# Layer-3 dense products rewritten as seven block products with weight pieces streamed through an SBUF ring, plus half-graph matmuls and a new PSUM split

A Trainium2 kernel in Tile, reviewed for correctness before it was run.

## The reference

~~~python
import numpy as np
import jax
import jax.numpy as jnp
def _softmax(x, axis=-1):
    return jax.nn.softmax(x, axis=axis)
def _gelu(x):
    return jax.nn.gelu(x, approximate=True)
def _silu(x):
    return jax.nn.silu(x)
def _sigmoid(x):
    return jax.nn.sigmoid(x)
def _layernorm(x, axis=-1, eps=1e-5):
    m = jnp.mean(x, axis=axis, keepdims=True)
    v = jnp.var(x, axis=axis, keepdims=True)
    return (x - m) / jnp.sqrt(v + eps)
def _scatter_add(tgt, idx, src, axis=0):
    return tgt.at[idx].add(src)
def _segment_sum(src, seg, n):
    return jax.ops.segment_sum(src, seg, n)
kernel_name = 'mk_adj_resnorm_d4_adj_512_accaa0'
def setup_inputs(seed: int = 0):
    np.random.seed(seed)
    _w = jnp.asarray
    def _rec_inputs():
        import jax
        import jax.numpy as jnp
        _gk = jax.random.key(seed)
        x = 7.22e-05 + 1 * jax.random.normal(jax.random.fold_in(_gk, 1), (128, 64, 512), jnp.float32)
        _a = jax.random.bernoulli(jax.random.fold_in(_gk, 2), 0.125, (128, 64, 64))
        _a = jnp.logical_or(_a, jnp.swapaxes(_a, -1, -2))
        _a = jnp.logical_or(_a, jnp.eye(64, dtype=bool))
        _af = _a.astype(jnp.float32)
        _af = _af * jax.random.uniform(jax.random.fold_in(_gk, 3), (128, 64, 64), jnp.float32, 0.05, 1)
        adj = _af
        _nm = jnp.ones((128, 64), dtype=bool)
        nodemask = jnp.where(_nm, 1.0, 0.0).astype(jnp.float32)
        return x, adj, nodemask
    x, adj, nodemask = _rec_inputs()
    def _L0_gnn_setup():
        import jax, jax.numpy as jnp
        import numpy as np
        B, N, D_IN, D_OUT = (4, 4096, 512, 512)
        key = jax.random.key(seed)
        k1, k2, k3, k4 = jax.random.split(key, 4)
        x = jax.random.normal(k1, (B, N, D_IN), dtype=jnp.float32)
        A_shape = jax.random.uniform(k2, (B, N, N), dtype=jnp.float32)
        w = jax.random.normal(k3, (D_IN, D_OUT), dtype=jnp.float32)
        a = jax.random.normal(k4, (D_OUT,), dtype=jnp.float32)
        return {'x': x, 'A_shape': A_shape, 'w': w, 'a': a}
    _L0_gnn_all = _L0_gnn_setup()
    _L0_gnn_in = {k: v for k, v in _L0_gnn_all.items() if k in ('w', 'a', )}
    del _L0_gnn_all
    def _L1_gnn_setup():
        import jax, jax.numpy as jnp
        import numpy as np
        B, N, D = (8, 2048, 512)
        key = jax.random.key(seed)
        ks = jax.random.split(key, 8)
        scale = 0.5 / np.sqrt(D)
        x = jax.random.normal(ks[0], (B, N, D), dtype=jnp.float32)
        adj = jax.random.uniform(ks[1], (B, N, N), dtype=jnp.float32)
        Wq_w = jax.random.normal(ks[2], (D, D), dtype=jnp.float32) * scale
        Wk_w = jax.random.normal(ks[3], (D, D), dtype=jnp.float32) * scale
        Wv_w = jax.random.normal(ks[4], (D, D), dtype=jnp.float32) * scale
        Wq_b = jnp.zeros((D,), dtype=jnp.float32)
        Wk_b = jnp.zeros((D,), dtype=jnp.float32)
        Wv_b = jnp.zeros((D,), dtype=jnp.float32)
        return {'x': x, 'adj': adj, 'Wq_w': Wq_w, 'Wq_b': Wq_b, 'Wk_w': Wk_w, 'Wk_b': Wk_b, 'Wv_w': Wv_w, 'Wv_b': Wv_b}
    _L1_gnn_all = _L1_gnn_setup()
    _L1_gnn_in = {k: v for k, v in _L1_gnn_all.items() if k in ('Wq_w', 'Wq_b', 'Wk_w', 'Wk_b', 'Wv_w', 'Wv_b', )}
    del _L1_gnn_all
    def _L2_gnn_setup():
        import jax, jax.numpy as jnp
        import numpy as np
        B, N, IN_DIM, ATT_DIM = (2, 8192, 512, 512)
        key = jax.random.key(seed)
        k1, k2, k3, k4 = jax.random.split(key, 4)
        X = jax.random.normal(k1, (B, N, IN_DIM), dtype=jnp.float32)
        adj = jax.random.uniform(k2, (B, N, N), dtype=jnp.float32)
        mask = jnp.ones((B, N), dtype=jnp.float32)
        Wqk = jax.random.normal(k3, (IN_DIM, 2 * ATT_DIM), dtype=jnp.float32) / np.sqrt(IN_DIM)
        Wv = jax.random.normal(k4, (IN_DIM, IN_DIM), dtype=jnp.float32) / np.sqrt(IN_DIM)
        return {'X': X, 'adj': adj, 'mask': mask, 'Wqk': Wqk, 'Wv': Wv}
    _L2_gnn_all = _L2_gnn_setup()
    _L2_gnn_in = {k: v for k, v in _L2_gnn_all.items() if k in ('Wqk', 'Wv', )}
    del _L2_gnn_all
    def _L3_gnn_setup():
        import jax, jax.numpy as jnp
        import numpy as np
        EPS_LN = 1e-05
        def hypergraph_conv(x, adj, W, b):
            N, C, _ = adj.shape
            H = (adj != 0).astype(x.dtype)
            w = adj.reshape(N, -1)[:, :C]
            xw = jnp.einsum('ncd,hd->nch', x, W)
            Dn = jnp.einsum('nce,ne->nc', H, w)
            Dn = jnp.where(Dn > 0, 1.0 / Dn, 0.0)
            Be = H.sum(axis=1)
            Be = jnp.where(Be > 0, 1.0 / Be, 0.0)
            m = Be[:, :, None] * jnp.einsum('nce,nch->neh', H, xw)
            out = Dn[:, :, None] * jnp.einsum('nce,neh->nch', H, m)
            return out + b
        def layer_norm(x, g, b):
            mu = jnp.mean(x, axis=-1, keepdims=True)
            var = jnp.var(x, axis=-1, keepdims=True)
            return (x - mu) * jax.lax.rsqrt(var + EPS_LN) * g + b
        key = jax.random.key(seed)
        ks = jax.random.split(key, 4)
        N, C, Din, Dh, Dout = (16, 1024, 512, 1024, 512)
        x = jax.random.normal(ks[0], (N, C, Din), dtype=jnp.float32)
        adj = jax.random.uniform(ks[1], (N, C, C), dtype=jnp.float32, minval=0.1, maxval=1.0)
        W1 = jax.random.normal(ks[2], (Dh, Din), dtype=jnp.float32) * (1.0 / np.sqrt(Din))
        b1 = jnp.zeros((Dh,), dtype=jnp.float32)
        gamma = jnp.ones((Dh,), dtype=jnp.float32)
        beta = jnp.zeros((Dh,), dtype=jnp.float32)
        W2 = jax.random.normal(ks[3], (Dout, Dh), dtype=jnp.float32) * (1.0 / np.sqrt(Dh))
        b2 = jnp.zeros((Dout,), dtype=jnp.float32)
        return {'x': x, 'adj': adj, 'W1': W1, 'b1': b1, 'gamma': gamma, 'beta': beta, 'W2': W2, 'b2': b2}
    _L3_gnn_all = _L3_gnn_setup()
    _L3_gnn_in = {k: v for k, v in _L3_gnn_all.items() if k in ('W1', 'b1', 'gamma', 'beta', 'W2', 'b2', )}
    del _L3_gnn_all
    return {
        "x": x,
        "adj": adj,
        "nodemask": nodemask,
        "L0_gnn_w": _L0_gnn_in["w"],
        "L0_gnn_a": _L0_gnn_in["a"],
        "L1_gnn_Wq_w": _L1_gnn_in["Wq_w"],
        "L1_gnn_Wq_b": _L1_gnn_in["Wq_b"],
        "L1_gnn_Wk_w": _L1_gnn_in["Wk_w"],
        "L1_gnn_Wk_b": _L1_gnn_in["Wk_b"],
        "L1_gnn_Wv_w": _L1_gnn_in["Wv_w"],
        "L1_gnn_Wv_b": _L1_gnn_in["Wv_b"],
        "L2_gnn_Wqk": _L2_gnn_in["Wqk"],
        "L2_gnn_Wv": _L2_gnn_in["Wv"],
        "L3_gnn_W1": _L3_gnn_in["W1"],
        "L3_gnn_b1": _L3_gnn_in["b1"],
        "L3_gnn_gamma": _L3_gnn_in["gamma"],
        "L3_gnn_beta": _L3_gnn_in["beta"],
        "L3_gnn_W2": _L3_gnn_in["W2"],
        "L3_gnn_b2": _L3_gnn_in["b2"],
    }
def reference(x, adj, nodemask, L0_gnn_w, L0_gnn_a, L1_gnn_Wq_w, L1_gnn_Wq_b, L1_gnn_Wk_w, L1_gnn_Wk_b, L1_gnn_Wv_w, L1_gnn_Wv_b, L2_gnn_Wqk, L2_gnn_Wv, L3_gnn_W1, L3_gnn_b1, L3_gnn_gamma, L3_gnn_beta, L3_gnn_W2, L3_gnn_b2):
    import jax
    import jax.numpy as jnp
    def _L0_gnn_ref(x, A_shape, w, a):
        import jax, jax.numpy as jnp
        import numpy as np
        B, N, D_IN, D_OUT = (4, 4096, 512, 512)
        y = x @ w
        s = y @ a
        A = s[..., :, None] + s[..., None, :]
        A = jnp.tanh(A / 8.0) * 8.0
        A = jnp.where(A >= 0, A, 0.1 * A)
        A = jnp.exp(A) * A_shape
        A = A / jnp.sum(A, axis=-1, keepdims=True)
        A = A * jnp.sum(A_shape, axis=-1, keepdims=True)
        out = A @ x @ w
        return out
    def _L1_gnn_ref(x, adj, Wq_w, Wq_b, Wk_w, Wk_b, Wv_w, Wv_b):
        import jax, jax.numpy as jnp
        import numpy as np
        B, N, D = (8, 2048, 512)
        query = jnp.einsum('bnd,od->bno', x, Wq_w) + Wq_b
        keyt = jnp.einsum('bnd,od->bno', x, Wk_w) + Wk_b
        value = jnp.einsum('bnd,od->bno', x, Wv_w) + Wv_b
        weight = jnp.einsum('bqd,bkd->bqk', query, keyt)
        weight = adj * jnp.exp(weight)
        weight = weight / jnp.sum(weight, axis=2, keepdims=True)
        return jnp.einsum('bqk,bkd->bqd', weight, value)
    def _L2_gnn_ref(X, adj, mask, Wqk, Wv):
        import jax, jax.numpy as jnp
        import numpy as np
        B, N, IN_DIM, ATT_DIM = (2, 8192, 512, 512)
        qk = X @ Wqk
        q, k = jnp.split(qk, 2, axis=-1)
        v = X @ Wv
        att_dim = q.shape[-1]
        inv_scale = 1.0 / jnp.sqrt(jnp.float32(att_dim))
        k_m = k * mask[:, :, None]
        agg = jnp.einsum('bij,bjd->bid', adj, k_m)
        w = inv_scale * mask * jnp.einsum('bid,bid->bi', q, agg)
        L = jax.nn.softmax(w, axis=1)[:, :, None] * v
        return L
    def _L3_gnn_ref(x, adj, W1, b1, gamma, beta, W2, b2):
        import jax, jax.numpy as jnp
        import numpy as np
        EPS_LN = 1e-05
        def hypergraph_conv(x, adj, W, b):
            N, C, _ = adj.shape
            H = (adj != 0).astype(x.dtype)
            w = adj.reshape(N, -1)[:, :C]
            xw = jnp.einsum('ncd,hd->nch', x, W)
            Dn = jnp.einsum('nce,ne->nc', H, w)
            Dn = jnp.where(Dn > 0, 1.0 / Dn, 0.0)
            Be = H.sum(axis=1)
            Be = jnp.where(Be > 0, 1.0 / Be, 0.0)
            m = Be[:, :, None] * jnp.einsum('nce,nch->neh', H, xw)
            out = Dn[:, :, None] * jnp.einsum('nce,neh->nch', H, m)
            return out + b
        def layer_norm(x, g, b):
            mu = jnp.mean(x, axis=-1, keepdims=True)
            var = jnp.var(x, axis=-1, keepdims=True)
            return (x - mu) * jax.lax.rsqrt(var + EPS_LN) * g + b
        h = jax.nn.relu(hypergraph_conv(x, adj, W1, b1))
        h = layer_norm(h, gamma, beta)
        y = hypergraph_conv(h, adj, W2, b2)
        return y + x
    x = _layernorm(x + _L0_gnn_ref(x, adj, L0_gnn_w, L0_gnn_a), axis=-1)
    x = _layernorm(x + _L1_gnn_ref(x, adj, L1_gnn_Wq_w, L1_gnn_Wq_b, L1_gnn_Wk_w, L1_gnn_Wk_b, L1_gnn_Wv_w, L1_gnn_Wv_b), axis=-1)
    x = _layernorm(x + _L2_gnn_ref(x, adj, nodemask, L2_gnn_Wqk, L2_gnn_Wv), axis=-1)
    x = _layernorm(x + _L3_gnn_ref(x, adj, L3_gnn_W1, L3_gnn_b1, L3_gnn_gamma, L3_gnn_beta, L3_gnn_W2, L3_gnn_b2), axis=-1)
    return x
~~~

## The kernel before

This version passed the check below.

~~~python
from collections import deque
from contextlib import ExitStack
import concourse.bass as bass
import concourse.tile as tile
from concourse import mybir
from concourse.bass import ts
from concourse.masks import make_identity
from concourse._compat import with_exitstack
FP = mybir.dt.float32
AF = mybir.ActivationFunctionType
ALU = mybir.AluOpType
AX = mybir.AxisListType
P = 128
B, N, D, DH = 128, 64, 512, 1024
T = B * N // P
GT = 2
NG = T // GT
CT = 8
GC = CT // GT
KC = D // P
KH = DH // P
IN_FLIGHT = 4
EPS = 1e-5
TINY = 1.1754944e-38
SCALE = float(D) ** -0.5
@with_exitstack
def kernel_body(
    ctx: ExitStack,
    tc: tile.TileContext,
    x,
    adjT,
    mask,
    w0,
    a0,
    wq1,
    wk1,
    wv1,
    bq1,
    bk1,
    bv1,
    wqk2,
    wv2,
    w3a,
    b3a,
    gamma,
    beta,
    w3b,
    b3b,
    out,
):
    nc = tc.nc
    cpool = ctx.enter_context(tc.tile_pool(name="const", bufs=1))
    xpool = ctx.enter_context(tc.tile_pool(name="xpool", bufs=IN_FLIGHT + 1))
    chunks = ctx.enter_context(tc.tile_pool(name="chunks", bufs=3))
    scratch = ctx.enter_context(tc.tile_pool(name="scratch", bufs=1))
    stage = ctx.enter_context(tc.tile_pool(name="stage", bufs=2))
    work = ctx.enter_context(tc.tile_pool(name="work", bufs=3))
    small = ctx.enter_context(tc.tile_pool(name="small", bufs=2 * IN_FLIGHT))
    ps_mm = ctx.enter_context(tc.tile_pool(name="ps_mm", bufs=4, space=bass.MemoryType.PSUM))
    ps_tr = ctx.enter_context(tc.tile_pool(name="ps_tr", bufs=2, space=bass.MemoryType.PSUM))
    ps_sm = ctx.enter_context(tc.tile_pool(name="ps_sm", bufs=2, space=bass.MemoryType.PSUM))
    ident = cpool.tile([P, P], FP, name="ident")
    make_identity(nc, ident)
    ones = cpool.tile([P, 1], FP, name="ones")
    nc.vector.memset(ones, 1.0)
    mhalf = cpool.tile([P, GT], FP, name="mhalf")
    nc.vector.memset(mhalf, -0.5)
    halves = ((slice(0, N), slice(0, N)), (slice(N, P), slice(N, P)))
    same = cpool.tile([P, P], FP, name="same")
    nc.vector.memset(same, 0.0)
    for rows, cols in halves:
        nc.vector.memset(same[rows, cols], 1.0)
    eye = cpool.tile([P, N], FP, name="eye")
    nc.vector.tensor_add(eye, ident[:, :N], ident[:, N:])
    def diagonals(name, n):
        made = []
        for i in range(n):
            t_ = cpool.tile([P, GT, P], FP, name=f"{name}{i}")
            nc.gpsimd.memset(t_, 0.0)
            made.append(t_)
        turn = [0]
        def take():
            turn[0] += 1
            return made[turn[0] % n]
        return take
    next_e = diagonals("e_bd", 3)
    next_h = diagonals("h_bd", 2)
    next_g = diagonals("g_bd", 3)
    x_g = x.rearrange("(g t p) d -> g p t d", t=GT, p=P)
    out_g = out.rearrange("(g t p) d -> g p t d", t=GT, p=P)
    xs, adjs, prepared = {}, {}, {}
    def load(g):
        xs[g] = xpool.tile([P, GT, D], FP, name="x")
        nc.sync.dma_start(out=xs[g], in_=x_g[g])
    def load_adj(c):
        adjs[c] = chunks.tile([P, CT, N], FP, name="adj")
        nc.sync.dma_start(out=adjs[c].rearrange("p t i -> p (t i)"), in_=adjT[:, ts(c, CT * N)])
    def bcast(vec, n, name):
        t_ = cpool.tile([P, n], FP, name=name)
        nc.gpsimd.dma_start(out=t_, in_=bass.AP(tensor=vec.tensor, offset=vec.offset, ap=[[0, P], [1, n]]))
        return t_
    def column(vec, n, name):
        t_ = cpool.tile([P, n], FP, name=name)
        nc.gpsimd.dma_start(out=t_, in_=bass.AP(tensor=vec.tensor, offset=vec.offset, ap=[[1, P], [P, n]]))
        return t_
    def weights(w, rows, cols, name, pool=None):
        t_ = (pool or cpool).tile([P, rows // P, cols], FP, name=name)
        nc.gpsimd.dma_start(out=t_, in_=w.rearrange("(c p) o -> p c o", p=P))
        return t_
    load_adj(0)
    load(0)
    w0_sb = weights(w0, D, D, "w0_sb")
    a0_b = work.tile([P, D], FP, name="junk")
    nc.gpsimd.dma_start(out=a0_b, in_=bass.AP(tensor=a0.tensor, offset=a0.offset, ap=[[0, P], [1, D]]))
    mask_c = cpool.tile([P, T], FP, name="mask_c")
    nc.gpsimd.dma_start(out=mask_c, in_=mask)
    wk1_sb = weights(wk1, D, D, "h", stage)
    wq1_sb = weights(wq1, D, D, "h", stage)
    bq_c = cpool.tile([P, KC], FP, name="bq_c")
    nc.gpsimd.dma_start(out=bq_c, in_=bq1)
    bk_c = cpool.tile([P, KC], FP, name="bk_c")
    nc.gpsimd.dma_start(out=bk_c, in_=bk1)
    wv1_sb = weights(wv1, D, D, "wv1_sb")
    bv1_b = bcast(bv1, D, "bv1_b")
    wqk_g = wqk2.rearrange("(h c p) o -> h p c o", h=2, p=P)
    wv2_sb = weights(wv2, D, D, "wv2_sb")
    w3a_sb = weights(w3a, D, DH, "w3a_sb")
    b3a_b = bcast(b3a, DH, "b3a_b")
    gamma_c = column(gamma, KH, "gamma_c")
    beta_c = column(beta, KH, "beta_c")
    w3b_sb = weights(w3b, DH, D, "w3b_sb")
    b3b_b = bcast(b3b, D, "b3b_b")
    u0_b = cpool.tile([P, D], FP, name="u0_b")
    m1_sb = cpool.tile([P, KC, D], FP, name="m1_sb")
    m2_sb = cpool.tile([P, KC, D], FP, name="m2_sb")
    r1_c = cpool.tile([P, KC], FP, name="r1_c")
    u1_b = cpool.tile([P, D], FP, name="u1_b")
    c1_c = cpool.tile([P, 1], FP, name="c1_c")
    bw_b = cpool.tile([P, D], FP, name="bw_b")
    def gram(dst, left, right):
        for c in range(KC):
            ps = ps_mm.tile([P, D], FP, name="mm")
            for k in range(KC):
                nc.tensor.matmul(ps, left[:, k, ts(c, P)], right[:, k, :], start=(k == 0), stop=(k == KC - 1))
            nc.scalar.copy(dst[:, c, :], ps)
    def prepare_0():
        u = small.tile([P, KC], FP, name="u0")
        for c in range(KC):
            row_dot(u[:, c : c + 1], w0_sb[:, c, :], 1.0, a0_b)
        ps = ps_mm.tile([P, D], FP, name="mm")
        for c in range(KC):
            nc.tensor.matmul(ps[:, ts(c, P)], u[:, c : c + 1].to_broadcast([P, P]), ident, start=True, stop=True)
        nc.scalar.copy(u0_b, ps)
    def prepare_1():
        gram(m1_sb, wk1_sb, wq1_sb)
        ps = ps_sm.tile([P, GT, P], FP, name="sm")
        for c in range(KC):
            for k in range(KC):
                nc.tensor.matmul(ps[:, 0, c : c + 1], wq1_sb[:, k, ts(c, P)], bk_c[:, k : k + 1],
                                 start=(k == 0), stop=(k == KC - 1))
        for k in range(KC):
            nc.tensor.matmul(ps[:, 0, KC : KC + 1], bq_c[:, k : k + 1].to_broadcast([P, P]), bk_c[:, k : k + 1],
                             start=(k == 0), stop=(k == KC - 1))
        nc.vector.tensor_copy(r1_c, ps[:, 0, :KC])
        nc.vector.tensor_copy(c1_c, ps[:, 0, KC : KC + 1])
        pu = ps_mm.tile([P, D], FP, name="mm")
        for k in range(KC):
            nc.tensor.matmul(pu, bq_c[:, k : k + 1].to_broadcast([P, P]), wk1_sb[:, k, :],
                             start=(k == 0), stop=(k == KC - 1))
        nc.scalar.copy(u1_b, pu)
    def prepare_2():
        wq2_sb = stage.tile([P, KC, D], FP, name="h")
        nc.gpsimd.dma_start(out=wq2_sb, in_=wqk_g[0])
        wk2_sb = stage.tile([P, KC, D], FP, name="h")
        nc.gpsimd.dma_start(out=wk2_sb, in_=wqk_g[1])
        gram(m2_sb, wq2_sb, wk2_sb)
    def prepare_3():
        ps = ps_mm.tile([P, D], FP, name="mm")
        for c in range(KH):
            nc.tensor.matmul(ps, beta_c[:, c : c + 1].to_broadcast([P, P]), w3b_sb[:, c, :],
                             start=(c == 0), stop=(c == KH - 1))
        nc.scalar.copy(bw_b, ps)
        for c in range(KH):
            nc.vector.tensor_scalar(w3b_sb[:, c, :], w3b_sb[:, c, :], gamma_c[:, c : c + 1], None, ALU.mult)
    eye_c = eye[:, None, :].to_broadcast([P, CT, N])
    def over_graph(v):
        ps = ps_mm.tile([P, CT, N], FP, name="mm")
        nc.tensor.matmul(ps.rearrange("p t i -> p (t i)"), same, v.rearrange("p t i -> p (t i)"),
                         start=True, stop=True)
        return ps
    def per_tile(v):
        return v[:, :, None].to_broadcast([P, CT, N])
    def prepare_chunk(c):
        adj = adjs[c]
        m = mask_c[:, ts(c, CT)]
        hA = scratch.tile([P, CT, N], FP, name="hA")
        nc.vector.tensor_scalar(hA, adj, 0.0, None, ALU.not_equal)
        be = small.tile([P, CT], FP, name="be", bufs=2)
        nc.vector.tensor_reduce(be, hA, AX.X, ALU.add)
        nc.vector.tensor_scalar(be, be, 1.0, None, ALU.max)
        nc.vector.reciprocal(be, be)
        hw = scratch.tile([P, CT, N], FP, name="hw")
        nc.gpsimd.tensor_mul(hw, hA, adj[:, :, 0:1].to_broadcast([P, CT, N]))
        md = scratch.tile([P, CT, N], FP, name="md")
        nc.gpsimd.tensor_mul(md, eye_c, per_tile(m))
        ps = over_graph(hw)
        dn = scratch.tile([P, CT, N], FP, name="dn")
        nc.vector.tensor_scalar(dn, ps, TINY, None, ALU.max)
        nc.vector.reciprocal(dn, dn)
        nc.vector.scalar_tensor_tensor(dn, ps, 0.0, dn, ALU.is_gt, ALU.mult)
        tmp = scratch.tile([P, CT, N], FP, name="hw")
        nc.vector.tensor_mul(tmp, over_graph(adj), eye_c)
        radj = chunks.tile([P, CT], FP, name="radj")
        nc.vector.tensor_reduce(radj, tmp, AX.X, ALU.add)
        bhd = chunks.tile([P, CT, N], FP, name="bhd")
        nc.gpsimd.tensor_mul(bhd, hA, per_tile(be))
        nc.gpsimd.tensor_mul(bhd, bhd, dn)
        nc.vector.tensor_mul(tmp, over_graph(hA), dn)
        nc.gpsimd.tensor_mul(tmp, tmp, eye_c)
        g1 = chunks.tile([P, CT], FP, name="g1")
        nc.vector.tensor_reduce(g1, tmp, AX.X, ALU.add)
        am = chunks.tile([P, CT, N], FP, name="am")
        nc.gpsimd.tensor_mul(am, adj, per_tile(m))
        nc.vector.tensor_mul(am, am, over_graph(md))
        prepared[c] = adj, bhd, am, radj, g1
    def transposed(xt):
        xT = work.tile([P, KC, GT * P], FP, name="xT")
        for t in range(GT):
            tr = ps_tr.tile([P, KC, P], FP, name="tr")
            for c in range(KC):
                nc.tensor.transpose(tr[:, c, :], xt[:, t, ts(c, P)], ident)
            nc.scalar.copy(xT[:, :, ts(t, P)], tr)
        return xT
    def gathered(xt, bd):
        gT = work.tile([P, KC, GT * P], FP, name="xT")
        for t in range(GT):
            tr = ps_tr.tile([P, KC, P], FP, name="tr")
            for c in range(KC):
                nc.tensor.matmul(tr[:, c, :], xt[:, t, ts(c, P)], bd[:, t, :], start=True, stop=True)
            nc.scalar.copy(gT[:, :, ts(t, P)], tr)
        return gT
    def product(lhsT, t, w, cols=slice(0, D), chunks=KC):
        ps = ps_mm.tile([P, D], FP, name="mm")
        for k in range(chunks):
            nc.tensor.matmul(ps, lhsT[:, k, ts(t, P)], w[:, k, cols], start=(k == 0), stop=(k == chunks - 1))
        return ps
    def product_T(xT, w, bias=None):
        zT = work.tile([P, KC, GT * P], FP, name="z")
        for c in range(KC):
            pz = ps_mm.tile([P, D], FP, name="mm")
            for k in range(KC):
                nc.tensor.matmul(pz[:, : GT * P], w[:, k, ts(c, P)], xT[:, k, :], start=(k == 0), stop=(k == KC - 1))
            if bias is None:
                nc.scalar.copy(zT[:, c, :], pz[:, : GT * P])
            else:
                nc.scalar.activation(zT[:, c, :], pz[:, : GT * P], AF.Identity, bias=bias[:, c : c + 1])
        return zT
    def scores(zT, xT):
        ps = ps_sm.tile([P, GT, P], FP, name="sm")
        for t in range(GT):
            for k in range(KC):
                for rows, cols in halves:
                    tok = slice(t * P + cols.start, t * P + cols.stop)
                    nc.tensor.matmul(ps[rows, t, :N], zT[:, k, tok], xT[:, k, tok],
                                     start=(k == 0), stop=(k == KC - 1))
        return ps[:, :, :N]
    def row_sums(bd):
        ps = ps_sm.tile([P, GT, P], FP, name="sm")
        for t in range(GT):
            nc.tensor.matmul(ps[:, t, 0:1], bd[:, t, :], ones, start=True, stop=True)
        return ps[:, :, 0]
    def rstd_of(mv):
        ve = small.tile([P, GT], FP, name="ve")
        nc.vector.tensor_scalar(ve, mv[:, :, 1], EPS, None, ALU.add)
        rstd = small.tile([P, GT], FP, name="rstd")
        nc.gpsimd.tensor_tensor(rstd, ve, mhalf, ALU.pow)
        return rstd
    def layer_norm(xt):
        st = small.tile([P, GT, 6], FP, name="st")
        mv = small.tile([P, GT, 2], FP, name="mv")
        for t in range(GT):
            nc.vector.bn_stats(st[:, t, :], xt[:, t, :])
            nc.vector.bn_aggr(mv[:, t, :], st[:, t, :])
        rstd = rstd_of(mv)
        for t in range(GT):
            nc.vector.tensor_scalar(xt[:, t, :], xt[:, t, :], mv[:, t, 0:1], rstd[:, t : t + 1],
                                    ALU.subtract, ALU.mult)
    def row_dot(dst, u, scale, v):
        junk = work.tile([P, D], FP, name="junk")
        nc.vector.scalar_tensor_tensor(junk, u, scale, v, ALU.mult, ALU.mult, accum_out=dst)
    def on_diagonal(dst, e, adj):
        for rows, cols in halves:
            nc.vector.tensor_mul(dst[rows, :, cols], e[rows], adj[rows])
        return dst
    def run(g):
        xt = xs.pop(g)
        adj, bhd, am, radj, g1 = prepared[g // GC]
        own = ts(g % GC, GT)
        adj, bhd, am, radj, g1 = adj[:, own], bhd[:, own], am[:, own], radj[:, own], g1[:, own]
        s = small.tile([P, GT], FP, name="s")
        for t in range(GT):
            row_dot(s[:, t : t + 1], xt[:, t, :], 1.0, u0_b)
        ps = ps_sm.tile([P, GT, P], FP, name="sm")
        for t in range(GT):
            for rows, cols in halves:
                nc.tensor.matmul(ps[rows, t, :N], s[:, t : t + 1].to_broadcast([P, N]), ident[:, cols],
                                 start=True, stop=True)
        e = work.tile([P, GT, N], FP, name="e")
        nc.vector.tensor_add(e, ps[:, :, :N], s[:, :, None].to_broadcast([P, GT, N]))
        nc.scalar.activation(e, e, AF.Tanh, scale=0.125)
        nc.vector.scalar_tensor_tensor(e, e, 0.1, e, ALU.mult, ALU.max)
        nc.scalar.activation(e, e, AF.Exp, scale=8.0)
        bd = on_diagonal(next_e(), e, adj)
        yield
        gT = gathered(xt, bd)
        f = small.tile([P, GT], FP, name="f")
        nc.vector.reciprocal(f, row_sums(bd))
        nc.vector.tensor_mul(f, f, radj)
        yield
        for t in range(GT):
            nc.vector.scalar_tensor_tensor(xt[:, t, :], product(gT, t, w0_sb), f[:, t : t + 1], xt[:, t, :],
                                           ALU.mult, ALU.add)
        layer_norm(xt)
        yield
        xT = transposed(xt)
        d = small.tile([P, GT], FP, name="d")
        for t in range(GT):
            row_dot(d[:, t : t + 1], xt[:, t, :], 1.0, u1_b)
        nc.vector.tensor_scalar(d, d, c1_c, None, ALU.add)
        for t in range(GT):
            nc.gpsimd.tensor_add(xt[:, t, :], xt[:, t, :], bv1_b)
        yield
        zT = product_T(xT, m1_sb, r1_c)
        v = work.tile([P, GT, D], FP, name="z")
        for t in range(GT):
            nc.scalar.copy(v[:, t, :], product(xT, t, wv1_sb))
        yield
        ps = scores(zT, xT)
        e = work.tile([P, GT, N], FP, name="e")
        for t in range(GT):
            nc.scalar.activation(e[:, t, :], ps[:, t, :], AF.Exp, bias=d[:, t : t + 1])
        bd = on_diagonal(next_e(), e, adj)
        yield
        f = small.tile([P, GT], FP, name="f")
        nc.vector.reciprocal(f, row_sums(bd))
        for t in range(GT):
            po = ps_mm.tile([P, D], FP, name="mm")
            nc.tensor.matmul(po, bd[:, t, :], v[:, t, :], start=True, stop=True)
            nc.vector.scalar_tensor_tensor(xt[:, t, :], po, f[:, t : t + 1], xt[:, t, :], ALU.mult, ALU.add)
        layer_norm(xt)
        h_bd = next_h()
        for rows, cols in halves:
            nc.vector.tensor_scalar(h_bd[rows, :, cols], adj[rows], 0.0, None, ALU.not_equal)
        yield
        xT = transposed(xt)
        yield
        zT = product_T(xT, m2_sb)
        yield
        ps = scores(xT, zT)
        pr = work.tile([P, GT, N], FP, name="e")
        nc.vector.tensor_mul(pr, ps, am)
        yield
        ps = ps_sm.tile([P, GT, P], FP, name="sm")
        pw = ps.rearrange("p t i -> p (t i)")[:, : GT * N]
        nc.tensor.matmul(pw, same, pr.rearrange("p t i -> p (t i)"), start=True, stop=True)
        pw = pw.rearrange("p (t i) -> p t i", i=N)
        mx = small.tile([P, GT], FP, name="mx")
        nc.vector.tensor_reduce(mx, pw, AX.X, ALU.max)
        nc.vector.tensor_scalar(mx, mx, -SCALE, None, ALU.mult)
        e = work.tile([P, GT, N], FP, name="e")
        for t in range(GT):
            nc.scalar.activation(e[:, t, :], pw[:, t, :], AF.Exp, bias=mx[:, t : t + 1], scale=SCALE)
        sw = small.tile([P, GT], FP, name="sw")
        nc.vector.tensor_reduce(sw, e, AX.X, ALU.add)
        nc.vector.reciprocal(sw, sw)
        nc.vector.tensor_mul(e, e, eye[:, None, :].to_broadcast([P, GT, N]))
        wc = small.tile([P, GT], FP, name="wc")
        nc.vector.tensor_reduce(wc, e, AX.X, ALU.add)
        nc.vector.tensor_mul(wc, wc, sw)
        pg = ps_sm.tile([P, GT, P], FP, name="sm")
        for t in range(GT):
            nc.tensor.matmul(pg[:, t, :N], h_bd[:, t, :], bhd[:, t, :], start=True, stop=True)
        gm = next_g()
        for rows, cols in halves:
            nc.scalar.copy(gm[rows, :, cols], pg[rows, :, :N])
        yield
        for t in range(GT):
            nc.vector.scalar_tensor_tensor(xt[:, t, :], product(xT, t, wv2_sb), wc[:, t : t + 1], xt[:, t, :],
                                           ALU.mult, ALU.add)
        layer_norm(xt)
        yield
        gT = gathered(xt, gm)
        for t in range(GT):
            c = work.tile([P, D], FP, name="junk")
            nc.gpsimd.tensor_scalar(c, bw_b, g1[:, t : t + 1], 1.0, ALU.mult, ALU.mult)
            nc.gpsimd.tensor_add(c, c, b3b_b)
            nc.gpsimd.tensor_scalar(xt[:, t, :], xt[:, t, :], 2.0, 0.0, ALU.mult, ALU.add)
            nc.gpsimd.tensor_add(xt[:, t, :], xt[:, t, :], c)
        yield
        h = stage.tile([P, GT, DH], FP, name="h")
        st = small.tile([P, GT, DH // D, 6], FP, name="st3")
        mv = small.tile([P, GT, 2], FP, name="mv")
        for t in range(GT):
            for i in range(DH // D):
                hi = h[:, t, ts(i, D)]
                nc.vector.tensor_add(hi, product(gT, t, w3a_sb, ts(i, D)), b3a_b[:, ts(i, D)])
                nc.scalar.activation(hi, hi, AF.Relu)
                nc.vector.bn_stats(st[:, t, i, :], hi)
            nc.vector.bn_aggr(mv[:, t, :], st[:, t].rearrange("p i s -> p (i s)"))
        rstd = rstd_of(mv)
        nm = small.tile([P, GT], FP, name="nm")
        nc.vector.scalar_tensor_tensor(nm, mv[:, :, 0], -1.0, rstd, ALU.mult, ALU.mult)
        for t in range(GT):
            nc.scalar.activation(h[:, t, :], h[:, t, :], AF.Identity, bias=nm[:, t : t + 1],
                                 scale=rstd[:, t : t + 1])
        yield
        ghT = []
        for t in range(GT):
            ghT.append(work.tile([P, KH, P], FP, name="ghT"))
            for i in range(KH // KC):
                tr = ps_tr.tile([P, KC, P], FP, name="tr")
                for c in range(KC):
                    nc.tensor.matmul(tr[:, c, :], h[:, t, ts(i * KC + c, P)], gm[:, t, :], start=True, stop=True)
                nc.scalar.copy(ghT[t][:, ts(i, KC), :], tr)
        yield
        for t in range(GT):
            nc.vector.tensor_add(xt[:, t, :], product(ghT[t], 0, w3b_sb, chunks=KH), xt[:, t, :])
        layer_norm(xt)
        nc.sync.dma_start(out=out_g[g], in_=xt)
    APART = 4
    prepare_0()
    prepare_chunk(0)
    running, g, step = deque(), 0, 0
    while g < NG or running:
        if g < NG and len(running) < IN_FLIGHT and step % APART == 0:
            running.append(run(g))
            g += 1
            if g < NG:
                load(g)
            if g % GC == 1 and g // GC + 1 < T // CT:
                load_adj(g // GC + 1)
            if g % GC == 2 and g // GC + 1 < T // CT:
                prepare_chunk(g // GC + 1)
        for r in reversed(list(running)):
            if next(r, running) is running:
                running.remove(r)
        if step == 2:
            prepare_1()
        if step == 4:
            prepare_2()
        if step == 7:
            prepare_3()
        step += 1
def kernel(**inputs):
    import numpy as np
    import concourse.bacc as bacc
    from concourse.bass_utils import run_bass_kernel_spmd
    i = {k: np.asarray(v) for k, v in inputs.items()}
    c = np.ascontiguousarray
    laid = {
        "x": i["x"].reshape(B * N, D),
        "adjT": c(i["adj"].reshape(T, 2, N, N).transpose(1, 3, 0, 2)).reshape(P, T * N),
        "mask": c(i["nodemask"].reshape(T, P).T),
        "w0": i["L0_gnn_w"],
        "a0": i["L0_gnn_a"],
        "wq1": i["L1_gnn_Wq_w"],
        "wk1": i["L1_gnn_Wk_w"],
        "wv1": c(i["L1_gnn_Wv_w"].T),
        "bq1": c(i["L1_gnn_Wq_b"].reshape(KC, P).T),
        "bk1": c(i["L1_gnn_Wk_b"].reshape(KC, P).T),
        "bv1": i["L1_gnn_Wv_b"],
        "wqk2": c(i["L2_gnn_Wqk"].T),
        "wv2": i["L2_gnn_Wv"],
        "w3a": c(i["L3_gnn_W1"].T),
        "b3a": i["L3_gnn_b1"],
        "gamma": i["L3_gnn_gamma"],
        "beta": i["L3_gnn_beta"],
        "w3b": c(i["L3_gnn_W2"].T),
        "b3b": i["L3_gnn_b2"],
    }
    nc = bacc.Bacc("TRN2", target_bir_lowering=False, num_devices=1)
    arrays, args = {}, []
    for name, a in laid.items():
        arrays[f"in_{name}_dram"] = c(a)
        args.append(nc.dram_tensor(f"in_{name}_dram", a.shape, mybir.dt.from_np(a.dtype), kind="ExternalInput").ap())
    args.append(nc.dram_tensor("out_dram", (B * N, D), FP, kind="ExternalOutput").ap())
    with tile.TileContext(nc) as tc:
        kernel_body(tc, *args)
    r = run_bass_kernel_spmd(nc, [arrays], core_ids=[0])
    return r.results[0]["out_dram"].reshape(B, N, D)
~~~

## The change

The two dense products of the last GNN layer are computed with the Winograd form of Strassen's method: each pair of token tiles and each weight is cut into 2×2 blocks, and seven block products replace eight. Weight quarters and their combinations are prepared once, kept in DRAM, and streamed through a six-slot SBUF ring in the order of use. The 128-wide block-diagonal operands of the row sums, the attention product and the adjacency product become two 64-row matmuls each. PSUM is divided again so that two banks hold the running block sums.

~~~diff
--- before.py
+++ after.py
@@ -19,8 +19,10 @@
 GC = CT // GT
 KC = D // P
 KH = DH // P
 IN_FLIGHT = 4
+RING = 6
+PIECE = 1024
 EPS = 1e-5
 TINY = 1.1754944e-38
 SCALE = float(D) ** -0.5
 @with_exitstack
@@ -55,11 +57,14 @@
     scratch = ctx.enter_context(tc.tile_pool(name="scratch", bufs=1))
     stage = ctx.enter_context(tc.tile_pool(name="stage", bufs=2))
     work = ctx.enter_context(tc.tile_pool(name="work", bufs=3))
     small = ctx.enter_context(tc.tile_pool(name="small", bufs=2 * IN_FLIGHT))
-    ps_mm = ctx.enter_context(tc.tile_pool(name="ps_mm", bufs=4, space=bass.MemoryType.PSUM))
+    ring = ctx.enter_context(tc.tile_pool(name="ring", bufs=RING))
+    dram = ctx.enter_context(tc.tile_pool(name="dram", bufs=1, space=bass.MemoryType.DRAM))
+    ps_mm = ctx.enter_context(tc.tile_pool(name="ps_mm", bufs=3, space=bass.MemoryType.PSUM))
+    ps_ch = ctx.enter_context(tc.tile_pool(name="ps_ch", bufs=1, space=bass.MemoryType.PSUM))
     ps_tr = ctx.enter_context(tc.tile_pool(name="ps_tr", bufs=2, space=bass.MemoryType.PSUM))
-    ps_sm = ctx.enter_context(tc.tile_pool(name="ps_sm", bufs=2, space=bass.MemoryType.PSUM))
+    ps_sm = ctx.enter_context(tc.tile_pool(name="ps_sm", bufs=1, space=bass.MemoryType.PSUM))
     ident = cpool.tile([P, P], FP, name="ident")
     make_identity(nc, ident)
     ones = cpool.tile([P, 1], FP, name="ones")
     nc.vector.memset(ones, 1.0)
@@ -82,10 +87,9 @@
         def take():
             turn[0] += 1
             return made[turn[0] % n]
         return take
-    next_e = diagonals("e_bd", 3)
-    next_h = diagonals("h_bd", 2)
+    next_e = diagonals("e_bd", 2)
     next_g = diagonals("g_bd", 3)
     x_g = x.rearrange("(g t p) d -> g p t d", t=GT, p=P)
     out_g = out.rearrange("(g t p) d -> g p t d", t=GT, p=P)
     xs, adjs, prepared = {}, {}, {}
@@ -123,13 +127,11 @@
     wv1_sb = weights(wv1, D, D, "wv1_sb")
     bv1_b = bcast(bv1, D, "bv1_b")
     wqk_g = wqk2.rearrange("(h c p) o -> h p c o", h=2, p=P)
     wv2_sb = weights(wv2, D, D, "wv2_sb")
-    w3a_sb = weights(w3a, D, DH, "w3a_sb")
     b3a_b = bcast(b3a, DH, "b3a_b")
     gamma_c = column(gamma, KH, "gamma_c")
     beta_c = column(beta, KH, "beta_c")
-    w3b_sb = weights(w3b, DH, D, "w3b_sb")
     b3b_b = bcast(b3b, D, "b3b_b")
     u0_b = cpool.tile([P, D], FP, name="u0_b")
     m1_sb = cpool.tile([P, KC, D], FP, name="m1_sb")
     m2_sb = cpool.tile([P, KC, D], FP, name="m2_sb")
@@ -173,16 +175,70 @@
         nc.gpsimd.dma_start(out=wq2_sb, in_=wqk_g[0])
         wk2_sb = stage.tile([P, KC, D], FP, name="h")
         nc.gpsimd.dma_start(out=wk2_sb, in_=wqk_g[1])
         gram(m2_sb, wq2_sb, wk2_sb)
-    def prepare_3():
+    USE = ("b11", "b21", "t2", "t1", "t3", "b22", "t4")
+    pieces = {}
+    def piece_tile():
+        return ring.tile([P, PIECE], FP, name="piece")
+    def quarters(w, rows, cols):
+        v = w.rearrange("(h c p) (i o) -> h i p c o", h=2, p=P, i=2)
+        return {f"b{h + 1}{i + 1}": v[h, i] for h in range(2) for i in range(2)}
+    def load_quarters(w, rows, cols):
+        made = {}
+        for name, src in quarters(w, rows, cols).items():
+            made[name] = piece_tile()
+            nc.sync.dma_start(out=made[name].rearrange("p (c o) -> p c o", o=cols // 2), in_=src)
+        return made
+    def combined(q):
+        t1, t2 = piece_tile(), piece_tile()
+        nc.gpsimd.tensor_sub(t1, q["b12"], q["b11"])
+        nc.vector.tensor_sub(t2, q["b22"], t1)
+        t3 = piece_tile()
+        nc.gpsimd.tensor_sub(t3, q["b22"], q["b12"])
+        t4 = piece_tile()
+        nc.vector.tensor_sub(t4, q["b21"], t2)
+        return {"t1": t1, "t2": t2, "t3": t3, "t4": t4}
+    def stored(name, tiles):
+        made = {}
+        for k, t_ in tiles.items():
+            made[k] = dram.tile([P, PIECE], FP, name=f"{name}_{k}")
+            nc.sync.dma_start(out=made[k], in_=t_)
+        return made
+    def prepare_3a():
+        q = load_quarters(w3a, D, DH)
+        pieces["a"] = {**quarters(w3a, D, DH), **stored("w3a", combined(q))}
+    def prepare_3b():
+        q = load_quarters(w3b, DH, D)
+        half = KH // 2
         ps = ps_mm.tile([P, D], FP, name="mm")
-        for c in range(KH):
-            nc.tensor.matmul(ps, beta_c[:, c : c + 1].to_broadcast([P, P]), w3b_sb[:, c, :],
-                             start=(c == 0), stop=(c == KH - 1))
+        for i in range(2):
+            for c in range(KH):
+                b = q[f"b{c // half + 1}{i + 1}"]
+                nc.tensor.matmul(ps[:, ts(i, D // 2)], beta_c[:, c : c + 1].to_broadcast([P, P]),
+                                 b[:, ts(c % half, D // 2)], start=(c == 0), stop=(c == KH - 1))
         nc.scalar.copy(bw_b, ps)
-        for c in range(KH):
-            nc.vector.tensor_scalar(w3b_sb[:, c, :], w3b_sb[:, c, :], gamma_c[:, c : c + 1], None, ALU.mult)
+        for i in range(2):
+            for c in range(KH):
+                b = q[f"b{c // half + 1}{i + 1}"][:, ts(c % half, D // 2)]
+                nc.vector.tensor_scalar(b, b, gamma_c[:, c : c + 1], None, ALU.mult)
+        kept = stored("w3b", {k: q[k] for k in ("b11", "b21", "b22")})
+        pieces["b"] = {**kept, **stored("w3b", combined(q))}
+    on_chip = deque()
+    fetched = [0]
+    def fetch():
+        n = fetched[0]
+        fetched[0] += 1
+        if n >= NG * 2 * len(USE):
+            return
+        which = "ab"[n // len(USE) % 2]
+        src = pieces[which][USE[n % len(USE)]]
+        t_ = piece_tile()
+        dst = t_
+        if len(src.shape) == 3:
+            dst = t_.rearrange("p (c o) -> p c o", c=src.shape[1])
+        nc.sync.dma_start(out=dst, in_=src)
+        on_chip.append(t_)
     eye_c = eye[:, None, :].to_broadcast([P, CT, N])
     def over_graph(v):
         ps = ps_mm.tile([P, CT, N], FP, name="mm")
         nc.tensor.matmul(ps.rearrange("p t i -> p (t i)"), same, v.rearrange("p t i -> p (t i)"),
@@ -263,13 +319,46 @@
                     tok = slice(t * P + cols.start, t * P + cols.stop)
                     nc.tensor.matmul(ps[rows, t, :N], zT[:, k, tok], xT[:, k, tok],
                                      start=(k == 0), stop=(k == KC - 1))
         return ps[:, :, :N]
-    def row_sums(bd):
+    def row_sums(e):
         ps = ps_sm.tile([P, GT, P], FP, name="sm")
         for t in range(GT):
-            nc.tensor.matmul(ps[:, t, 0:1], bd[:, t, :], ones, start=True, stop=True)
+            for h, (rows, _) in enumerate(halves):
+                nc.tensor.matmul(ps[rows, t, 0:1], e(t, h), ones[rows], start=True, stop=True)
         return ps[:, :, 0]
+    def side_sums(s, a):
+        nc.vector.tensor_add(s[0], a["21"], a["22"])
+        nc.gpsimd.tensor_sub(s[2], a["11"], a["21"])
+        nc.vector.tensor_sub(s[1], s[0], a["11"])
+        nc.vector.tensor_sub(s[3], a["12"], s[1])
+    def seven_products(a, s, base, dst):
+        n = a["11"].shape[1]
+        def times(ps, left, first, last):
+            b = on_chip.popleft().rearrange("p (c o) -> p c o", c=n)
+            for k in range(n):
+                nc.tensor.matmul(ps, left[:, k, :], b[:, k, :], start=first and k == 0, stop=k == n - 1,
+                                 skip_group_check=True)
+            fetch()
+        w = PIECE // n
+        x = ps_ch.tile([P, D], FP, name="chx")[:, :w]
+        y = ps_mm.tile([P, D], FP, name="mm")[:, :w]
+        z = ps_ch.tile([P, D], FP, name="chz")[:, :w]
+        add = nc.vector.tensor_add
+        times(x, a["11"], True, False)
+        add(dst["11"], x, base["11"])
+        times(y, a["12"], True, True)
+        add(dst["11"], y, dst["11"])
+        times(x, s[1], False, False)
+        add(dst["12"], x, base["12"])
+        times(z, s[0], True, False)
+        add(dst["22"], z, base["22"])
+        times(x, s[2], False, False)
+        add(dst["22"], x, dst["22"])
+        times(z, s[3], False, True)
+        add(dst["12"], z, dst["12"])
+        times(x, a["22"], False, True)
+        add(dst["21"], x, base["21"])
     def rstd_of(mv):
         ve = small.tile([P, GT], FP, name="ve")
         nc.vector.tensor_scalar(ve, mv[:, :, 1], EPS, None, ALU.add)
         rstd = small.tile([P, GT], FP, name="rstd")
@@ -313,9 +402,9 @@
         bd = on_diagonal(next_e(), e, adj)
         yield
         gT = gathered(xt, bd)
         f = small.tile([P, GT], FP, name="f")
-        nc.vector.reciprocal(f, row_sums(bd))
+        nc.vector.reciprocal(f, row_sums(lambda t, h: bd[halves[h][0], t, halves[h][1]]))
         nc.vector.tensor_mul(f, f, radj)
         yield
         for t in range(GT):
             nc.vector.scalar_tensor_tensor(xt[:, t, :], product(gT, t, w0_sb), f[:, t : t + 1], xt[:, t, :],
@@ -338,20 +427,20 @@
         ps = scores(zT, xT)
         e = work.tile([P, GT, N], FP, name="e")
         for t in range(GT):
             nc.scalar.activation(e[:, t, :], ps[:, t, :], AF.Exp, bias=d[:, t : t + 1])
-        bd = on_diagonal(next_e(), e, adj)
+        nc.vector.tensor_mul(e, e, adj)
         yield
         f = small.tile([P, GT], FP, name="f")
-        nc.vector.reciprocal(f, row_sums(bd))
+        nc.vector.reciprocal(f, row_sums(lambda t, h: e[halves[h][0], t, :]))
         for t in range(GT):
             po = ps_mm.tile([P, D], FP, name="mm")
-            nc.tensor.matmul(po, bd[:, t, :], v[:, t, :], start=True, stop=True)
+            for rows, _ in halves:
+                nc.tensor.matmul(po[rows], e[rows, t, :], v[rows, t, :], start=True, stop=True)
             nc.vector.scalar_tensor_tensor(xt[:, t, :], po, f[:, t : t + 1], xt[:, t, :], ALU.mult, ALU.add)
         layer_norm(xt)
-        h_bd = next_h()
-        for rows, cols in halves:
-            nc.vector.tensor_scalar(h_bd[rows, :, cols], adj[rows], 0.0, None, ALU.not_equal)
+        hT = work.tile([P, GT, N], FP, name="hT")
+        nc.vector.tensor_scalar(hT, adj, 0.0, None, ALU.not_equal)
         yield
         xT = transposed(xt)
         yield
         zT = product_T(xT, m2_sb)
@@ -378,9 +467,10 @@
         nc.vector.tensor_reduce(wc, e, AX.X, ALU.add)
         nc.vector.tensor_mul(wc, wc, sw)
         pg = ps_sm.tile([P, GT, P], FP, name="sm")
         for t in range(GT):
-            nc.tensor.matmul(pg[:, t, :N], h_bd[:, t, :], bhd[:, t, :], start=True, stop=True)
+            for rows, _ in halves:
+                nc.tensor.matmul(pg[rows, t, :N], hT[rows, t, :], bhd[rows, t, :], start=True, stop=True)
         gm = next_g()
         for rows, cols in halves:
             nc.scalar.copy(gm[rows, :, cols], pg[rows, :, :N])
         yield
@@ -395,16 +485,20 @@
             nc.gpsimd.tensor_scalar(c, bw_b, g1[:, t : t + 1], 1.0, ALU.mult, ALU.mult)
             nc.gpsimd.tensor_add(c, c, b3b_b)
             nc.gpsimd.tensor_scalar(xt[:, t, :], xt[:, t, :], 2.0, 0.0, ALU.mult, ALU.add)
             nc.gpsimd.tensor_add(xt[:, t, :], xt[:, t, :], c)
-        yield
         h = stage.tile([P, GT, DH], FP, name="h")
+        a = {f"{t + 1}{i + 1}": gT[:, ts(i, KC // 2), ts(t, P)] for t in range(GT) for i in range(2)}
+        room = [h[:, 1, ts(i, D // 2)].rearrange("p (k q) -> p k q", q=P) for i in (2, 3, 0, 1)]
+        side_sums(room, a)
+        yield
+        blocks = {f"{t + 1}{i + 1}": h[:, t, ts(i, D)] for t in range(GT) for i in range(2)}
+        seven_products(a, room, {k: b3a_b[:, ts(int(k[1]) - 1, D)] for k in blocks}, blocks)
         st = small.tile([P, GT, DH // D, 6], FP, name="st3")
         mv = small.tile([P, GT, 2], FP, name="mv")
         for t in range(GT):
             for i in range(DH // D):
                 hi = h[:, t, ts(i, D)]
-                nc.vector.tensor_add(hi, product(gT, t, w3a_sb, ts(i, D)), b3a_b[:, ts(i, D)])
                 nc.scalar.activation(hi, hi, AF.Relu)
                 nc.vector.bn_stats(st[:, t, i, :], hi)
             nc.vector.bn_aggr(mv[:, t, :], st[:, t].rearrange("p i s -> p (i s)"))
         rstd = rstd_of(mv)
@@ -421,11 +515,14 @@
                 tr = ps_tr.tile([P, KC, P], FP, name="tr")
                 for c in range(KC):
                     nc.tensor.matmul(tr[:, c, :], h[:, t, ts(i * KC + c, P)], gm[:, t, :], start=True, stop=True)
                 nc.scalar.copy(ghT[t][:, ts(i, KC), :], tr)
-        yield
-        for t in range(GT):
-            nc.vector.tensor_add(xt[:, t, :], product(ghT[t], 0, w3b_sb, chunks=KH), xt[:, t, :])
+        a = {f"{t + 1}{i + 1}": ghT[t][:, ts(i, KC), :] for t in range(GT) for i in range(2)}
+        room = [h[:, t, ts(i, D)].rearrange("p (k q) -> p k q", q=P) for t in range(GT) for i in range(2)]
+        side_sums(room, a)
+        yield
+        blocks = {f"{t + 1}{i + 1}": xt[:, t, ts(i, D // 2)] for t in range(GT) for i in range(2)}
+        seven_products(a, room, blocks, blocks)
         layer_norm(xt)
         nc.sync.dma_start(out=out_g[g], in_=xt)
     APART = 4
     prepare_0()
@@ -447,10 +544,14 @@
         if step == 2:
             prepare_1()
         if step == 4:
             prepare_2()
+        if step == 5:
+            prepare_3a()
         if step == 7:
-            prepare_3()
+            prepare_3b()
+            for _ in range(RING):
+                fetch()
         step += 1
 def kernel(**inputs):
     import numpy as np
     import concourse.bacc as bacc
~~~

## The check

The check is the build for the chip, then a run in the instruction-level simulator with its race detector on. The run must end, and the outputs must be finite and agree with the reference within bounds. The ways it can end:

A. it passes
B. a data race: two accesses to the same memory (SBUF, PSUM or DRAM) that nothing orders, a PSUM bank conflict among them
C. a semaphore race: a wait that different increments can meet, or an increment or clear that is not ordered with a wait and can change what the wait sees
D. deadlock or hang: instructions wait on each other for ever, whether the build finds the cycle, the simulator stops, or the run times out
E. NaN or inf turns up in an output or on the way
F. wrong values: finite, but they differ from the reference by more than the check allows
G. a read of memory that was never written or still holds another tile's data, or an access out of bounds
H. the build refuses the kernel: no space, an operand or instruction that the hardware rules do not allow, or a check of the builder such as low-precision accumulation
I. the chip stops the program with an error

## The review, before the run

**Algebra.** `side_sums` gives S1=A21+A22, S3=A11−A21, S2=S1−A11 and S4=A12−S2. `combined` gives T1=B12−B11, T2=B22−T1, T3=B22−B12 and `t4`=B21−T2, which is −T4. Bank `x` holds P1, then +P6, then +P7, then +A22·t4. Bank `z` holds P5, then +P3. The adds produce C11=P1+P2, C12=U2+P5+P3, C22=U3+P5 and C21=U3−P4. All four are correct. `USE` lists b11, b21, t2, t1, t3, b22, t4, which matches the left operands in call order.

**Piece order across groups.** `run` still has 15 yields, so group g starts at step 4g. Its first `seven_products` is at 4g+13, its second at 4g+15, and the next group's first at 4g+17. Consumption is strictly a, b, a, b, as in `"ab"[n // len(USE) % 2]`. Pops total 32·14=448, and `fetch` stops at the same number.

**Ring slots.** Six fetches fill six slots. Each later `fetch()` follows the matmuls that read the popped piece. During preparation eight tiles pass through six slots. `t3` needs b11's slot, whose last reader is the `t1` subtraction. `t4` needs b12's slot, whose last reader is `t3`. In `prepare_3b` the bias matmul, gamma scaling and `kept` stores are all traced before those writes. No cycle appears.

**Scratch in h.** The first product puts S1 and S2 in `h[:,1,512:1024]`, and S3 and S4 in `h[:,1,0:512]`. `dst["22"]` is written after `times(x, s[1]…)` and `times(z, s[0]…)`. `dst["21"]` is written last. The second product uses h only after the `ghT` matmuls have read it, and writes `xt`. Tile tracks these overlaps.

**PSUM.** Banks are 3+2+2+1=8. In `times`, `start` is true only for the first product into a bank, so later products accumulate on bits still set. Nothing else starts a group in the `chx` or `chz` bank between. The Trainium skill's PSUM page allows a synchronised read in the middle of accumulation, and the tile dependency orders the vector read before the next matmul. `stop` is set on the last matmul of each product, and `skip_group_check=True` covers the reopening.

**One `sm` bank.** Each `sm` tile is fully read before the code writes the next. The hard spot is phase 1. The `xT` tag has three slots, and `gathered` wants a fourth while phases 5, 9 and 13 still read the others. That was already so before the change. `row_sums` needs only `bd`, frees `sm`, and phase 5 `scores` then releases an `xT` slot without needing `tr`, `mm` or the waiting tile.

**Other lifetimes.** `e` now lives from phase 5 to phase 6; three slots suffice. `hT` has at most two live tiles in three slots. `h` is live from phase 12 to 15, one group at a time, in two slots. Two `e_bd` tiles suffice, since only phase 0 takes one.

**Half matmuls.** lhsT, rhs and output all start at partition 0 or 64. Outputs go to disjoint quadrants. Block-diagonal zeros contributed nothing, so the sums are the same. All read PSUM elements are written.

**Shapes and space.** w3a pieces are [128,2,512] and w3b pieces [128,4,256], both 1024 wide. SBUF loses 35840 bytes per partition and gains 24576+1536. DRAM tiles are stored before being fetched, and Tile orders the two.

**Numerics.** A node whose `dn` is zero gave an exactly zero row. C12 can now hold rounding residue of about 3e-7 when the paired row is nonzero. Layer norm scales it by at most 316, to roughly 1e-4, and it is then averaged over neighbours. This should be harmless.

**Least trusted.** The place that deserves least trust is the reopened accumulation in `times`, which depends on the simulator accepting `start=False` after a stop. Slot progress with the reduced PSUM pools comes next.

A 0.81, B 0.03, C 0.01, D 0.05, E 0.01, F 0.03, G 0.02, H 0.04, I 0.00
Forecast: A

## The result

The version passed the check. It also gave the right result on a Trainium2 chip.

## Why

The version passed the check and gave the right result on a Trainium2 chip. No run with a part left out is shown, so what follows rests on the code and on those two results.

**Block algebra.** `side_sums` forms S1, S3, S2 and S4. `combined` forms T1, T2, T3 and `t4` = B21 − T2, the negative of the usual T4. That sign lets `times(x, a["22"], False, True)` add its product and still give C21 = U3 − P4.

`USE` lists b11, b21, t2, t1, t3, b22, t4, and the left operands come as A11, A12, S2, S1, S3, S4, A22. Exchanging two names there would keep every shape legal and give finite wrong numbers (not run).

**Running sums in PSUM.** `chx` holds P1, then U2, then U3, then C21's sum. `chz` holds P5, then P5 + P3. The matmul sets `start=first and k == 0`, and `first` is true once per bank per call, so later products add. Each bank is its own tag with one slot, and `y` comes from `mm`, so no other group's start clears their written-bits in between.

The vector reads fall between products: `add(dst["12"], x, base["12"])` must see U2 before `times(x, s[2], False, False)` adds P7. The tile dependency on `x` orders them. A `start` on every product would have dropped the products already in the bank: P1, P6 and P7 in `chx`, P5 in `chz` (not run).

**Scratch inside the output.** In the first product the four S blocks lie in `h[:, 1, :]`, which is also dst 21 and dst 22. The order `(2, 3, 0, 1)` puts S1 and S2 in columns 512:1024, where dst 22 is first written after both have been used. S3 and S4 lie in columns 0:512, where dst 21 is written last. With the order `(0, 1, 2, 3)`, dst 22 would overwrite S3 and S4 before their products (not run).

**Streamed pieces.** A run has 15 yields and groups start four steps apart. Group g takes its pieces at steps 4g+13 and 4g+15, and group g+1 at 4g+17. Use is therefore a, b, a, b, as `"ab"[n // len(USE) % 2]` fetches. There are 32 · 14 = 448 pops, and `fetch` stops at 448. Six fetches fill the six slots, and each later one is traced after the matmuls that read the popped piece.

**Slots under the smaller PSUM pools.** The banks add up to 3 + 2 + 2 + 1 = 8. In steady state phase 1, with its copy into `gT`, is earliest in its step. The three `xT` holders are older groups, whose last reads come later in code order: phase 5, phase 11 and phase 13.

If none of them has finished, the copy waits for the first to release. Phase 5 can run meanwhile. Its `scores` needs the one `sm` bank, which phase 1's `row_sums` takes first but gives back, since `row_sums` reads `bd` and the constant `ones`, not `gT`. Had `row_sums` read `gT`, phase 5 could not have released its slot first; the release would have had to come from phase 13, which takes no `sm` tile (not run).

**Half matmuls.** Operands and output share rows 0:64 or 64:128. The terms left out were zeros of the block-diagonal tiles.

**Not settled.** The results do not show the numerical margin, whether the copy into `gT` ever really waited, or what exactly `skip_group_check=True` relaxes. They do show that the reopened accumulation was accepted and came out right.

## On a chip

The half matmuls use two row tiles on one PSUM bank; the Trainium skill's PSUM page says that writes from two row tiles of one tiling mode into one bank and quadrant collide with an error or silently wrong sums. It also quotes a wider rule from AWS, that different row tiles cannot access one bank at the same time. Nothing shown says that the simulator models either. The code sends the two halves to different quadrants, which avoids the measured collision but not what AWS's wording forbids if the two overlap, and the reported chip result was right. Other inputs and repeated runs on the chip are not shown.

## The review in hindsight

The forecast of A was right. The deciding steps were the full expansion of the four C blocks against `USE` and the call order, and the check that `start` is true only for the first product into each bank. The slot argument for the single `sm` bank also holds: it names the fourth `xT` tile and shows that phase 5 can still run.

There are two small gaps. The numerics paragraph says "C12 can now hold rounding residue", but the same happens to C21 and C22 when the second tile's row is zero and the first's is not. There U3 is A11 times B11 − T2 + T3, which is zero only up to rounding. The same size estimate covers it.

The half-matmul paragraph stops at "disjoint quadrants" and does not say that these are this kernel's first products with two row tiles into one bank, which is why that separation matters. Neither gap changed the letter.

## What to carry to other kernels

When a product is rewritten as a Strassen-type scheme with shared accumulators, expand every output block symbolically, and match the order of the streamed operands to the order of the calls. For each PSUM bank list the starts, the mid-group reads and the later additions, and check that no other group starts in that bank meanwhile. When scratch lies inside the output, check for each block that its last read comes before the first write of the output over it. When a pool shrinks, place the waiters and holders of each tag in code order and confirm that some holder can finish without the waiting tile.
